# Two cross-attention layers with cos-sin and quantised feed-forward blocks

A Trainium2 kernel in raw Bass, and a series of changes to it. Each change is traced through the code, then its result is given.

The kernel runs a LoRA cross-attention layer, a cos-sin feed-forward block and a rotary cross-attention layer over 32 batches each, then a quantised feed-forward block, holding the residual `x_res` in SBUF. Every engine runs its own program of steps with sixteen slots; `due` places the operation of batch n at step n minus the first number of its `PLACE` entry, in the slot given by the second. Scores and their transposes go through PSUM banks, the scalar engine takes the exponentials into `prob`, and the attention output is copied from `eo` to the two `osb` buffers. The `dn` DMA gathers the softmax denominators into `den`, the `mg` DMAs merge the two halves of `osb`, and `rs` and `rb` spread the reciprocals through DRAM. Within a block this kernel orders one engine or DMA against another by semaphore counts.

## The inputs

The reference program's inputs, by name, type and shape:

~~~text
x: float32 [32, 256, 256]
ctx_1024: float32 [32, 256, 256]
L0_xattn_Wq: float32 [256, 256]
L0_xattn_bq: float32 [256]
L0_xattn_Aq: float32 [256, 16]
L0_xattn_Bq: float32 [16, 256]
L0_xattn_Wk: float32 [256, 256]
L0_xattn_bk: float32 [256]
L0_xattn_Ak: float32 [256, 16]
L0_xattn_Bk: float32 [16, 256]
L0_xattn_Wv: float32 [256, 256]
L0_xattn_bv: float32 [256]
L0_xattn_Av: float32 [256, 16]
L0_xattn_Bv: float32 [16, 256]
L0_xattn_Wo: float32 [256, 256]
L0_xattn_bo: float32 [256]
L0_xattn_Ao: float32 [256, 16]
L0_xattn_Bo: float32 [16, 256]
L0_ffn_theta: float32 [256, 256]
L0_ffn_phi: float32 [256, 256]
L0_ffn_theta_noise: float32 [256, 256]
L0_ffn_phi_noise: float32 [256, 256]
L1_xattn_Wq: float32 [256, 256]
L1_xattn_bq: float32 [256]
L1_xattn_Wk: float32 [256, 256]
L1_xattn_bk: float32 [256]
L1_xattn_Wv: float32 [256, 256]
L1_xattn_bv: float32 [256]
L1_xattn_Wo: float32 [256, 256]
L1_xattn_bo: float32 [256]
L1_ffn_W_in: float32 [256, 1024]
L1_ffn_b_in: float32 [1024]
L1_ffn_W_out: float32 [1024, 256]
L1_ffn_b_out: float32 [256]
~~~

## The kernel

This version passes the check below. Parts that the changes do not touch are left out, as marked.

~~~python
from contextlib import ExitStack
from dataclasses import dataclass
import numpy as np
import concourse.bass as bass
from concourse import mybir
F32 = mybir.dt.float32
F32R = mybir.dt.float32r
ALU = mybir.AluOpType
ACT = mybir.ActivationFunctionType
AX = mybir.AxisListType
B, S, D = 32, 256, 256
H, HD = 16, 16
RANK = 16
DFF = 1024
P = 128
KT = D // P
NT = S // P
TILES = B * NT
FT = DFF // P
HT = H // KT
SLOT = 32
CHUNK = 512
CT = CHUNK // P
NCH = B * S // CHUNK
LORA_SCALE = 2.0
EPS = 1e-5
MAGIC = 1.5 * 2.0 ** 23
TWO_PI = 2 * np.pi
ROWS = 3 * HD
HJ = HT // 2
VS = HD + 1
MR = 2 * HJ * KT * NT
def after(eng, sem, value):
    if not (isinstance(value, int) and value <= 0):
        eng.wait_ge(sem, value)
def waits(eng, passed, *counts):
    for sem, value in counts:
        after(eng, sem, value)
    eng.sem_inc(passed, 1)
class Core:
    def __init__(self, nc, ctx):
        self.nc, self.ctx = nc, ctx
        self.passed = ctx.enter_context(nc.semaphore("passed"))
    def sb(self, ctx, name, shape, dt=F32):
        return ctx.enter_context(self.nc.sbuf_tensor(name, shape, dt))
    def ps(self, ctx, name, shape):
        return ctx.enter_context(self.nc.psum_tensor(name, shape, F32))
    def sems(self, prefix, names):
        return {n: self.ctx.enter_context(self.nc.semaphore(f"{prefix}_{n}")) for n in names.split()}
PLACE = (
    {"xn": (3, 11), "xT": (4, 12), "xTh": (4, 12), "xTl": (4, 12), "q0": (3, 3), "q1": (3, 5), "ctx": (4, 13),
     "ch": (1, 2), "cl": (1, 6), "cs": (2, 6), "k0": (3, 15), "k1": (3, 15), "v0": (2, 12), "v1": (2, 12),
     "ve": (2, 15), "ke": (3, 15), "qe": (3, 10), "hh": (1, 11), "hl": (1, 12), "st0": (2, 15), "st1": (1, 3),
     "ms0": (1, 7), "mT0": (1, 9), "me0": (1, 8), "ml0": (1, 15), "pv00": (0, 10), "pv01": (0, 14),
     "pe0": (0, 14), "ms1": (1, 15), "mT1": (0, 1), "me1": (0, 1), "ml1": (0, 6), "pv10": (0, 15),
     "pv11": (0, 15), "pe1": (-1, 1), "dn": (-1, 3), "mg": (-1, 7), "rd": (-1, 12), "rs": (-2, 2),
     "rb": (-2, 6), "ym": (-4, 0), "yh": (-4, 1), "yl": (-4, 7), "o0": (-3, 1), "o1": (-3, 7), "xa": (-3, 15),
     "bn": (-4, 13), "ag": (-4, 13)},
    {"xn": (4, 8), "xT": (4, 13), "xTh": (4, 13), "xTl": (4, 15), "q0": (3, 1), "q1": (3, 7), "ctx": (2, 7),
     "k0": (3, 7), "k1": (3, 7), "v0": (2, 13), "v1": (2, 15), "ve": (2, 15), "ke": (3, 9), "qe": (3, 6),
     "rot": (2, 13), "rb1": (3, 10), "rb2": (3, 13), "rb3": (2, 0), "hh": (2, 3), "hl": (2, 0), "st0": (1, 12),
     "st1": (0, 4), "ms0": (1, 7), "mT0": (1, 11), "me0": (1, 11), "ml0": (-1, 0), "pv00": (0, 9),
     "pv01": (0, 11), "pe0": (0, 14), "ms1": (1, 15), "mT1": (0, 1), "me1": (0, 0), "ml1": (-1, 10),
     "pv10": (0, 15), "pv11": (0, 15), "pe1": (-1, 0), "dn": (-1, 2), "mg": (-1, 6), "rd": (-1, 7),
     "rs": (-3, 2), "rb": (-3, 9), "ym": (-2, 2), "yh": (-2, 11), "yl": (-2, 8), "o0": (-2, 15), "o1": (-3, 5),
     "xa": (-3, 9), "bn": (-3, 15), "ag": (-3, 15), "ex": (-3, 13)},
)
BANK = (
    {"xT": 0, "q": 0, "k": 0, "v": 2, "mT0": 2, "mT1": 2, "o": 1},
    {"xT": 0, "q": 1, "k": 2, "v": 1, "mT0": 1, "mT1": 2, "o": 0},
)
HELD = (
    {"xT": (("q", 1), ("k", 2), ("xT", 1)), "q": (("k", 1), ("xT", 0), ("q", 1)),
     "k": (("xT", -1), ("q", 0), ("k", 1)), "v": (("mT0", 1), ("mT1", 2), ("v", 1)),
     "mT0": (("mT1", 1), ("v", 0), ("mT0", 1)), "mT1": (("v", -1), ("mT0", 0), ("mT1", 1)), "o": (("o", 1),)},
    {"xT": (("o", 7), ("xT", 1)), "q": (("v", 2), ("mT0", 3), ("q", 1)), "k": (("mT1", 3), ("k", 1)),
     "v": (("mT0", 1), ("q", -1), ("v", 1)), "mT0": (("q", -2), ("v", 0), ("mT0", 1)),
     "mT1": (("k", -2), ("mT1", 1)), "o": (("xT", -6), ("o", 1))},
)
@dataclass
class Stage:
    first: int
    end: int
    begin: tuple
    program: tuple
    pieces: tuple
    loaded: tuple
class Shared:
    def __init__(self, core, ctx):
        def sb(name, shape, dt=F32):
            return core.sb(ctx, f"L_{name}", shape, dt)
        def ps(name, shape):
            return core.ps(ctx, f"L_{name}", shape)
        self.qst = [sb(f"qst{j}", [P, HJ, KT, S], F32R) for j in range(2)]
        self.kst = [sb(f"kst{j}", [P, HJ, KT, S], F32R) for j in range(2)]
        self.prob = [sb(f"prob{j}", [P, NT, HJ, KT, S]) for j in range(2)]
        self.vext = [sb(f"vext{j}", [P, NT, H * VS]) for j in range(3)]
        self.whl = {n: sb(f"w{n}", [P, 2, KT, D], F32R) for n in "qkvo"}
        self.cT = [sb(f"cT{j}", [P, 2, KT, S], F32R) for j in range(2)]
        self.xn = sb("xn", [P, NT, D])
        self.xT = sb("xT", [P, 2, KT, S], F32R)
        self.hl = sb("hl", [P, 4, KT, S], F32R)
        self.osb = [sb(f"osb{j}", [P, 2, KT, S]) for j in range(2)]
        self.yT = sb("yT", [P, KT, S])
        self.yhl = sb("yhl", [P, 2, KT, S], F32R)
        self.rb = sb("rb", [P, KT, S])
        self.negm = sb("negm", [P, 2, 2, MR // 2])
        self.mhi = sb("mhi", [MR, P], F32R)
        self.mT = [sb(f"mT{c}", [MR, P], F32R) for c in range(2)]
        self.less_high = sb("less_high", [MR, 1])
        self.den = sb("den", [P, 32])
        self.rden = sb("rden", [P, 32])
        self.bqk = sb("bqk", [P, 2, KT])
        self.bvc = sb("bvc", [P, KT])
        self.bo = sb("bo", [P, D])
        self.bohl = sb("bohl", [P, D], F32R)
        self.pick = sb("pick", [P, P], F32R)
        self.bst = sb("bst", [P, 16, 6])
        self.mvt = sb("mvt", [P, 16, 2])
        self.kq = sb("kq", [P, 2, KT, S])
        self.kqr = sb("kqr", [P, 2, KT, S])
        self.cs = sb("cs", [P, 2, S])
        self.f_rstd, self.f_nmr = sb("f_rstd", [P, TILES]), sb("f_nmr", [P, TILES])
        self.s_bank = ps("s_bank", [P, 2, KT, S])
        self.t_bank = ps("t_bank", [P, 2, KT, S])
        self.eo = ps("eo", [P, KT, S])
        self.misc = [ps(f"misc{j}", [P, KT, S]) for j in range(3)]
def attention(core, layer, sem, f_sem, tiles, w, x_res, stats, extent, consts, src, scratch):
    nc = core.nc
    rope = layer == 1
    qst, kst, prob, vext, whl = tiles.qst, tiles.kst, tiles.prob, tiles.vext, tiles.whl
    NC = 2 if rope else 1
    cT, xn, xT, hl, osb, yT, yhl, rb = tiles.cT, tiles.xn, tiles.xT, tiles.hl, tiles.osb, tiles.yT, tiles.yhl, tiles.rb
    negm, mhi, mT, less_high, den, rden = tiles.negm, tiles.mhi, tiles.mT, tiles.less_high, tiles.den, tiles.rden
    bqk, bvc, bo, bohl, pick, bst, mvt = tiles.bqk, tiles.bvc, tiles.bo, tiles.bohl, tiles.pick, tiles.bst, tiles.mvt
    kq, kqr, cs = tiles.kq, tiles.kqr, tiles.cs
# ... lines 137 to 140 left out
    ones = prob[1][32:34, 0, :, :, :]
    bvx = osb[0][:, 0, :, 0:P]
    KQ_HIGH, KQ_LOW = hl[:, 0:4:2, :, :], hl[:, 1:4:2, :, :]
    nmr, rstd = stats[:, :, 0], stats[:, :, 1]
    s_bank = [tiles.s_bank[:, j, :, :] for j in range(2)]
    t_bank = [tiles.t_bank[:, j, :, :] for j in range(2)]
    eo, misc = tiles.eo, tiles.misc
    bank = {n: misc[j] for n, j in BANK[layer].items()}
    ident, eps = consts["ident"], consts["eps"]
    r_dram, c_dram = scratch["r"], scratch["c"]
    lo, hi = B * layer, B * (layer + 1)
    sem = dict(sem, **core.sems(f"L{layer}", "b_load w_load rstd ones_set bvx ones0 pe_bo bo whl_q whl_k whl_v whl_o"
                                + (" rot prod sum" if rope else " lora lora_w less v_set eo_set pick high_c"
                                   " x_load0 x_load1 x_load2 x_load3 x_load4 ident")))
    place = PLACE[layer]
    first, end = lo - max(a for a, _ in place.values()), hi - min(a for a, _ in place.values())
    def on(n):
        return lo <= n < hi
    def due(op, i, k):
        ahead, slot = place[op]
        return [i + ahead] if slot == k and on(i + ahead) else []
    biases = 16 * (4 if rope else 3)
    weights = 16 * 4 * (1 if rope else 3)
    lora_banks = (misc[0], misc[1], s_bank[0], s_bank[1])
    LOADED = (0, 8, 22, 36, 50, TILES)
    def ready(n):
        return 3 * ((n - lo) // 8 + 1) if rope else 3 if 2 * n < LOADED[1] else 6
    def sync_begin(sp):
        if rope:
            sp.wait_ge(sem["pe_pv"], 4 * lo)
            sp.wait_ge(sem["act_q"], lo)
            sp.wait_ge(sem["act_k"], lo)
            sp.wait_ge(sem["c_store"], 16 * lo)
        else:
            xt = src["x"].rearrange("b (t p) f -> p (b t) f", p=P)
            sp.dma_start(x_res[:, 0:LOADED[1], :], xt[:, 0:LOADED[1], :]).then_inc(sem["x_load0"], 16)
            sp.dma_start(ident[:, :], src["ident"]).then_inc(sem["ident"], 16)
        for n in "qkvo":
            if not rope:
                sp.dma_start(lora_a[n], w[f"A{n}T"]).then_inc(sem["w_load"], 16)
                sp.dma_start(lora_b[n], w[f"B{n}"]).then_inc(sem["w_load"], 16)
            sp.dma_start(raw[n], w[f"W{n}"].rearrange("(k p) o -> p k o", p=P)).then_inc(sem["w_load"], 16)
        sp.dma_start(bqk[:, :, :], w["bqk"]).then_inc(sem["b_load"], 16)
        sp.dma_start(bvc[:, :], w["bv"]).then_inc(sem["b_load"], 16)
        sp.dma_start(bo[:, :], w["bo"].rearrange("(a n) -> a n", a=1).to_broadcast([P, D])).then_inc(sem["b_load"], 16)
        if rope:
            sp.dma_start(cs[:, :, :], src["rope"]).then_inc(sem["b_load"], 16)
    def sync_rest_of_x(sp):
        xt = src["x"].rearrange("b (t p) f -> p (b t) f", p=P)
        for j in range(1, 5):
            sp.dma_start(x_res[:, LOADED[j]:LOADED[j + 1], :], xt[:, LOADED[j]:LOADED[j + 1], :]).then_inc(sem[f"x_load{j}"], 16)
    def sync_program(sp):
        def all_ones():
            sp.wait_ge(sem["ones_set"], 1)
            for buf in kst:
                for u in range(2):
                    sp.dma_start(buf[64 * u + ROWS:64 * u + ROWS + 2, :, :, :].bitcast(F32), ones).then_inc(sem["ones0"], 16)
        def stack(n, h):
            u = n % 2 ^ h
            for dst, parts in ((kst[n % 2], (0, 0, 1)), (qst[n % 2], (2, 3, 2))):
                for c, part in enumerate(parts):
                    sp.dma_start(dst[64 * u + c:64 * u + ROWS:3, :, :, :].bitcast(F32), hl[h::2, part, :, :].bitcast(F32)).then_inc(sem[f"stack{h}"], 16)
        def maxima(n, h):
            u = n % 2 ^ h
            sp.wait_ge(sem["dve_mT"], 2 * n + h + 1)
            sp.dma_start(qst[n % 2][64 * u + ROWS:64 * u + ROWS + 2, :, :, :].bitcast(F32), mT[h][:, :].bitcast(F32)).then_inc(sem[f"m_load{h}"], 16)
        def step(i):
            for k in range(16):
                for h in range(2):
                    for n in due(f"ml{h}", i, k):
                        maxima(n, h)
                for n in due("rs", i, k):
                    sp.wait_ge(sem["dve_rd"], n + 1)
                    after(sp, sem["r_load"], 16 * n)
                    sp.dma_start(r_dram.rearrange("(p n) -> p n", p=P), rden[:, :]).then_inc(sem["r_store"], 16)
                for n in due("rb", i, k):
                    sp.wait_ge(sem["r_store"], 16 * (n + 1))
                    after(sp, sem["pool_y"], n)
                    sp.dma_start(rb[:, :, :], r_dram.rearrange("(h a n) -> h a n", h=8, a=1).to_broadcast([8, HD, KT * S])).then_inc(sem["r_load"], 16)
                for h in range(2):
                    for n in due(f"st{h}", i, k):
                        sp.wait_ge(sem["pool_low"], n + 1)
                        after(sp, sem["pe_t"], 16 * (n - 2) + 8 * h + 8)
                        after(sp, sem[f"stack{h}"], 96 * n)
                        if rope and n <= lo + 1:
                            sp.wait_ge(f_sem["pe_mm"], B)
                            sp.wait_ge(f_sem["dve_x"], B)
                        stack(n, h)
                        if n == lo and h == 0:
                            all_ones()
                for n in due("ctx", i, k):
                    if rope:
                        after(sp, sem["pe_v"], max(n - 1, lo))
                        after(sp, sem["pe_k"], max(n - 1, lo))
                        after(sp, sem["ctx_load"], 16 * n)
                        sp.dma_start(cT[n % 2][:, :, :, :].bitcast(F32), c_dram[n - lo]).then_inc(sem["ctx_load"], 16)
                    else:
                        after(sp, sem["pool_c"], n - 1)
                        after(sp, sem["ctx_load"], 16 * n)
                        sp.dma_start(ctx_in[n % 2], src["ctxT"][n - lo]).then_inc(sem["ctx_load"], 16)
                if not rope:
                    for n in due("cs", i, k):
                        sp.wait_ge(sem["pool_c"], n + 1)
                        sp.dma_start(c_dram[n - lo], cT[0][:, :, :, :].bitcast(F32)).then_inc(sem["c_store"], 16)
                else:
                    for n in due("rot", i, k):
                        sp.wait_ge(sem["act_k"], n + 1)
                        sp.wait_ge(sem["act_q"], n + 1)
                        after(sp, sem["sum"], n - lo)
                        for h in range(2):
                            sp.dma_start(kqr[64 * h:64 * (h + 1), :, :, :], kq[64 * (1 - h):64 * (2 - h), :, :, :]).then_inc(sem["rot"], 16)
        return step
    def high_low(eng, n, of):
        eng.tensor_copy(whl[n][:, 0, :, :], of).then_inc(sem[f"whl_{n}"], 1)
        eng.wait_ge(sem[f"whl_{n}"], 1)
        eng.tensor_tensor(whl[n][:, 1, :, :], of, whl[n][:, 0, :, :].bitcast(F32), ALU.subtract).then_inc(sem[f"whl_{n}"], 1)
    def gpsimd_begin(pool):
        if rope:
            pool.wait_ge(sem["pe_pv"], 4 * lo)
            pool.wait_ge(sem["pool_yl"], lo)
        pool.memset(ones, 1.0).then_inc(sem["ones_set"], 1)
        pool.wait_ge(sem["ones_set"], 1)
        if not rope:
            for buf in vext:
                ins = pool.memset(buf[:, :, HD::VS], 1.0)
            ins.then_inc(sem["v_set"], 1)
            pool.memset(pick[:, :].bitcast(F32), 0.0).then_inc(sem["pick"], 1)
            pool.wait_ge(sem["pick"], 1)
            for row in (0, 32):
                pool.memset(pick[row:row + 1, :].bitcast(F32), 1.0).then_inc(sem["pick"], 1)
            pool.wait_ge(sem["pick"], 3)
        else:
            pool.wait_ge(sem["pe_o"], lo)
        pool.memset(bohl[:, :].bitcast(F32), 0.0).then_inc(sem["bo"], 1)
        pool.wait_ge(sem["b_load"], biases)
        pool.tensor_copy(bvx, bvc[:, :].unsqueeze(2).to_broadcast([P, KT, P])).then_inc(sem["bvx"], 1)
        if rope:
            pool.wait_ge(sem["w_load"], weights)
            for n in "qkvo":
                high_low(pool, n, raw[n])
        else:
            for j, n in enumerate("vo"):
                pool.wait_ge(sem["lora_w"], j + 1)
                high_low(pool, n, raw[n])
    def gpsimd_program(pool):
        def times(n, tile, c):
            pool.wait_ge(sem["rot"], 32 * (n - lo + 1))
            flat = tile[:, :, :, :].rearrange("p c t q -> p (c t) q")
            pool.tensor_tensor(flat, flat, cs[:, c, :].unsqueeze(1).to_broadcast([P, 2 * KT, S]), ALU.mult).then_inc(sem["prod"], 1)
        def step(i):
            for k in range(16):
# ... lines 292 to 299 left out
                for n in due("ym", i, k):
                    pool.wait_ge(sem["r_load"], 16 * (n + 1))
                    pool.wait_ge(sem["merge"], 64 * (n + 1))
                    after(pool, sem["pool_yl"], n)
                    pool.tensor_tensor(yT[:, :, :], osb[n % 2][:, 0, :, :], rb[:, :, :], ALU.mult).then_inc(sem["pool_y"], 1)
                if not rope:
                    for n in due("yh", i, k):
# ... lines 307 to 362 left out
    def tensor_program(pe):
        TERMS = ((0, 0), (0, 1), (1, 0))
# ... lines 365 to 377 left out
        def project(x, f, act):
            for j, (k, cw, ca) in enumerate((k, cw, ca) for cw, ca in TERMS for k in range(KT)):
                mm = pe.matmul(bank[x][:, f, :], whl[x][:, cw, k, P * f:P * (f + 1)], act[:, ca, k, :], start=j == 0, stop=j == 5)
            return mm
        def project_rows(x, t, act):
            if x == "o":
                pe.matmul(bank[x][:, t, :], pick[:, :], bohl[:, :], start=True, stop=False)
            for j, (k, cw, ca) in enumerate((k, cw, ca) for cw, ca in TERMS for k in range(KT)):
                mm = pe.matmul(bank[x][:, t, :], act[:, ca, k, P * t:P * (t + 1)], whl[x][:, cw, k, :], start=j == 0 and x != "o", stop=j == 5)
            return mm
# ... lines 388 to 419 left out
        def step(i):
            for k in range(16):
# ... lines 422 to 441 left out
                    pe.wait_ge(sem["dve_xT"], n + 1)
                    project("q", 0, xT)
                for n in due("q1", i, k):
                    project("q", 1, xT).then_inc(sem["pe_q"], 1)
                for n in due("k0", i, k):
                    read_out("k", n)
                    if rope:
                        pe.wait_ge(sem["ctx_load"], 16 * (n + 1))
                    else:
                        pe.wait_ge(sem["pool_c"], n + 1)
                    project("k", 0, cT[n % NC])
                for n in due("k1", i, k):
                    project("k", 1, cT[n % NC]).then_inc(sem["pe_k"], 1)
                for n in due("v0", i, k):
                    read_out("v", n)
                    if rope:
                        pe.wait_ge(sem["ctx_load"], 16 * (n + 1))
                    else:
                        pe.wait_ge(sem["pool_c"], n + 1)
                    project_rows("v", 0, cT[n % NC])
                for n in due("v1", i, k):
                    project_rows("v", 1, cT[n % NC]).then_inc(sem["pe_v"], 1)
                for n in due("o0", i, k):
                    read_out("o", n)
                    pe.wait_ge(sem["pool_yl"], n + 1)
                    project_rows("o", 0, yhl)
                for n in due("o1", i, k):
                    project_rows("o", 1, yhl).then_inc(sem["pe_o"], 1)
                for h in range(2):
                    for t in range(KT):
                        for n in due(f"pv{h}{t}", i, k):
                            if t == 0:
                                pe.wait_ge(sem["act_p"], 16 * n + 8 * (h + 1))
                                pe.wait_ge(sem["act_v"], n + 1)
                                after(pe, sem["act_eo"], 2 * n + h)
                                if n == 0 and h == 0:
                                    pe.wait_ge(sem["eo_set"], 1)
                            for kt in range(NT):
                                for j in range(HJ):
                                    head = HT * t + HJ * h + j
                                    mm = pe.matmul(eo[SLOT * j:SLOT * j + VS, t, :], vext[n % 3][:, kt, VS * head:VS * (head + 1)],
                                                   prob[h][:, kt, j, t, :], start=kt == 0, stop=kt == NT - 1)
                            mm.then_inc(sem["pe_pv"], 1)
        return step
    def scalar_root(act, rows):
        act.activation(rstd[:, rows], rstd[:, rows], ACT.Sqrt, bias=eps[:, :]).then_inc(sem["rstd"], 1)
    def scalar_begin(act):
        if not rope:
            act.wait_ge(sem["x_stats"], 1)
            scalar_root(act, slice(0, LOADED[1]))
            act.wait_ge(sem["v_set"], 1)
        act.wait_ge(sem["b_load"], biases)
    def scalar_program(act):
        def step(i):
            for k in range(16):
                if on(i):
                    h, j, kt = k // 8, k % 8 // 2, k % 2
                    act.wait_ge(sem["pe_t"], 16 * i + k + 1)
                    if k % 8 == 0:
                        after(act, sem["pe_pv"], 4 * (i - 1) + 2 * h + 2)
                    act.activation(prob[h][:, kt, j, :, :], t_bank[k % 2][:, :, :], ACT.Exp, scale=HD ** -0.5).then_inc(sem["act_p"], 1)
                for h in range(2):
                    for n in due(f"ms{h}", i, k):
                        act.wait_ge(sem["dve_s"], 16 * n + 8 * (h + 1))
                        after(act, sem["pe_mT"], 2 * (n - 1) + h + 1)
                        act.activation(negm[:, h, 1, :], negm[:, h, 0, :], ACT.Copy).then_inc(sem["act_m"], 1)
                for h in range(2):
                    for n in due(f"pe{h}", i, k):
                        act.wait_ge(sem["pe_pv"], 4 * n + 2 * h + 2)
                        after(act, sem["pool_y"], n - 1)
                        act.activation(osb[n % 2][:, h, :, :], eo[:, :, :], ACT.Copy).then_inc(sem["act_eo"], 1)
                for n in due("dn", i, k):
                    act.wait_ge(sem["act_eo"], 2 * n + 2)
                    after(act, sem["dve_rd"], n)
                    act.dma_start(den[:, :], osb[n % 2][HD:P:32, :, :, :]).then_inc(sem["den_load"], 16)
                for n in due("mg", i, k):
                    act.wait_ge(sem["den_load"], 16 * (n + 1))
                    after(act, sem["merge"], 64 * n)
                    for g in range(4):
                        act.dma_start(osb[n % 2][32 * g + HD:32 * (g + 1), 0, :, :],
                                     osb[n % 2][32 * g:32 * g + HD, 1, :, :]).then_inc(sem["merge"], 16)
                for n in due("xTh", i, k):
                    act.wait_ge(sem["pe_xT"], n + 1)
                    after(act, sem["pe_q"], n)
                    act.activation(xT[:, 0, :, :], bank["xT"][:, :, :], ACT.Copy).then_inc(sem["act_xT"], 1)
                for c, x in enumerate("kq"):
                    for n in due(f"{x}e", i, k):
                        act.wait_ge(sem[f"pe_{x}"], n + 1)
                        after(act, sem["pool_low"], n)
                        for f in range(KT):
                            ins = act.activation(kq[:, c, f, :], bank[x][:, f, :], ACT.Identity, bias=bqk[:, 1 - c, f:f + 1])
                        ins.then_inc(sem[f"act_{x}"], 1)
                for n in due("ve", i, k):
                    act.wait_ge(sem["pe_v"], n + 1)
                    after(act, sem["pe_pv"], 4 * (n - 2))
                    act.activation(vext[n % 3][:, :, :].rearrange("p t (h s) -> p t h s", s=VS)[:, :, :, 0:HD],
                                   bank["v"][:, :, :].rearrange("p t (h d) -> p t h d", d=HD), ACT.Copy).then_inc(sem["act_v"], 1)
                if rope:
                    for n in due("hh", i, k):
                        act.wait_ge(sem["sum"], n - lo + 1)
                        for h in range(2):
                            after(act, sem[f"stack{h}"], 96 * n)
                        act.activation(KQ_HIGH, kq[:, :, :, :], ACT.Copy).then_inc(sem["high_kq"], 1)
                    for n in due("yh", i, k):
                        act.wait_ge(sem["pool_y"], n + 1)
                        after(act, sem["pe_o"], n)
                        act.activation(yhl[:, 0, :, :], yT[:, :, :], ACT.Copy).then_inc(sem["high_y"], 1)
        return step
    def vector_statistics(dve, j):
        dve.wait_ge(sem[f"x_load{j}"], 16)
        count = LOADED[j + 1] - LOADED[j]
        after(dve, sem["x_stats"], j)
        for t in range(count):
            ins = dve.bn_stats(bst[:, t, :], x_res[:, LOADED[j] + t, :])
        ins.then_inc(sem["x_bn"], 1)
        dve.wait_ge(sem["x_bn"], j + 1)
        for t in range(count):
            ins = dve.bn_aggr(mvt[:, t, :], bst[:, t, :])
        ins.then_inc(sem["x_ag"], 1)
        dve.wait_ge(sem["x_ag"], j + 1)
        dve.tensor_copy(stats[:, LOADED[j]:LOADED[j + 1], :], mvt[:, 0:count, :]).then_inc(sem["x_stats"], 1)
    def vector_inverse(dve, group, rows):
        dve.wait_ge(sem["rstd"], 3 * group + 1)
        dve.reciprocal(rstd[:, rows], rstd[:, rows]).then_inc(sem["rstd"], 1)
        dve.wait_ge(sem["rstd"], 3 * group + 2)
        dve.scalar_tensor_tensor(out=nmr[:, rows], in0=nmr[:, rows], scalar=-1.0, in1=rstd[:, rows],
                                 op0=ALU.mult, op1=ALU.mult).then_inc(sem["rstd"], 1)
    def vector_begin(dve):
        if not rope:
            dve.memset(eo[:, :, :], 0.0).then_inc(sem["eo_set"], 1)
            vector_statistics(dve, 0)
            vector_inverse(dve, 0, slice(0, LOADED[1]))
            dve.wait_ge(sem["ident"], 16)
            dve.tensor_reduce(less_high[:, :], ident[0:MR, MR // 2:MR], AX.X, ALU.add, negate=True).then_inc(sem["less"], 1)
            dve.wait_ge(sem["less"], 1)
            dve.wait_ge(sem["w_load"], weights)
            for j, n in enumerate("voqk"):
                dve.wait_ge(sem["lora"], 4)
                dve.scalar_tensor_tensor(out=raw[n], in0=lora_banks["qkvo".index(n)][:, :, :], scalar=LORA_SCALE, in1=raw[n],
                                         op0=ALU.mult, op1=ALU.add).then_inc(sem["lora_w"], 1)
            for j, n in enumerate("qk"):
                dve.wait_ge(sem["lora_w"], j + 3)
                high_low(dve, n, raw[n])
        dve.wait_ge(sem["b_load"], biases)
        dve.wait_ge(sem["pe_bo"], 1)
        dve.wait_ge(sem["bo"], 1)
        dve.tensor_tensor(bo[:, :], misc[0][:, 0, :], bo[:, :], ALU.add).then_inc(sem["bo"], 1)
        dve.wait_ge(sem["bo"], 2)
        for row in (0, 32):
            ins = dve.tensor_copy(bohl[row:row + 1, :], bo[row:row + 1, :])
        ins.then_inc(sem["bo"], 1)
        dve.wait_ge(sem["bo"], 3)
        dve.tensor_tensor(bohl[32:33, :], bo[32:33, :], bohl[32:33, :].bitcast(F32), ALU.subtract).then_inc(sem["bo"], 1)
    def vector_program(dve):
        def step(i, slot=-1, piece=None):
            for k in range(16):
# ... lines 598 to 615 left out
                for n in due("xTl", i, k):
                    dve.wait_ge(sem["act_xT"], n + 1)
                    dve.tensor_tensor(xT[:, 1, :, :], bank["xT"][:, :, :], xT[:, 0, :, :].bitcast(F32), ALU.subtract).then_inc(sem["dve_xT"], 1)
                for n in due("rd", i, k):
                    dve.wait_ge(sem["den_load"], 16 * (n + 1))
                    after(dve, sem["r_store"], 16 * n)
                    dve.reciprocal(rden[:, :], den[:, :]).then_inc(sem["dve_rd"], 1)
                for n in due("xa", i, k):
                    dve.wait_ge(sem["pe_o"], n + 1)
# ... lines 625 to 647 left out
def cos_sin_ffn(sem, l_sem, tiles, x_res, stats, consts, src):
    def flat(tile):
        return tile[:, :, :, :].rearrange("p j t s -> p (j t s)")
# ... lines 651 to 666 left out
    def sync_begin(sp):
        sp.wait_ge(l_sem["pool_low"], B)
        sp.wait_ge(l_sem["pool_c"], B)
        for j, (a, b) in enumerate((("theta", "theta_noise"), ("phi", "phi_noise"))):
            sp.dma_start(ang[:, :, j, :], src[a].rearrange("(k p) o -> p k o", p=P)).then_inc(sem["load"], 16)
            sp.dma_start(noise[:, :, j, :], src[b].rearrange("(k p) o -> p k o", p=P)).then_inc(sem["load"], 16)
# ... lines 673 to 690 left out
    def scalar_angles(act):
        act.wait_ge(sem["cs"], 1)
        for j in range(2):
            act.activation(cs[:, :, D * j:D * (j + 1)], ang[:, :, j, :], ACT.Sin).then_inc(sem["cs"], 1)
    def vector_parts(dve):
        dve.wait_ge(sem["cs"], 3)
        dve.wait_ge(l_sem["pe_t"], 16 * (B - 1))
        dve.tensor_copy(cshl[:, 0, :, :], cs).then_inc(sem["cs"], 1)
        dve.wait_ge(sem["cs"], 4)
        dve.tensor_tensor(cshl[:, 1, :, :], cs, cshl[:, 0, :, :].bitcast(F32), ALU.subtract).then_inc(sem["cs"], 1)
    def vector_variance(dve, g):
        dve.wait_ge(l_sem["dve_st"], (B - 4, B)[g])
        dve.tensor_copy(rstd[:, groups[g]], stats[:, groups[g], 1]).then_inc(sem["rstd"], 1)
    def scalar_root(act, g):
        act.wait_ge(sem["rstd"], 4 * g + 1)
        act.activation(rstd[:, groups[g]], rstd[:, groups[g]], ACT.Sqrt, bias=eps[:, :]).then_inc(sem["rstd"], 1)
    def vector_inverse(dve, g):
        dve.wait_ge(sem["rstd"], 4 * g + 2)
        dve.reciprocal(rstd[:, groups[g]], rstd[:, groups[g]]).then_inc(sem["rstd"], 1)
        dve.wait_ge(sem["rstd"], 4 * g + 3)
        dve.scalar_tensor_tensor(out=nmr[:, groups[g]], in0=stats[:, groups[g], 0], scalar=-1.0, in1=rstd[:, groups[g]],
                                 op0=ALU.mult, op1=ALU.mult).then_inc(sem["rstd"], 1)
    def tensor_program(pe):
        def step(i):
            n, q = i + 1, (i + 1) % 2
            if n < B:
                pe.wait_ge(sem["act_xn"], n + 1)
                if n == 0:
                    pe.wait_ge(l_sem["act_eo"], 2 * B)
                after(pe, sem["dve_xT"], n)
                for k in range(KT):
# ... lines 722 to 740 left out
        def normalise(n):
            act.wait_ge(sem["rstd"], 4 if 2 * n < early else 8)
            if n == 0:
                act.wait_ge(l_sem["pe_pv"], 4 * B - 2)
            after(act, sem["pe_xT"], n - 1)
            for t in range(NT):
                tile = slice(2 * n + t, 2 * n + t + 1)
                ins = act.activation(xn[n % 2][:, t, :], x_res[:, 2 * n + t, :], ACT.Identity, bias=nmr[:, tile], scale=rstd[:, tile])
            ins.then_inc(sem["act_xn"], 1)
# ... lines 750 to 795 left out
def two_pi_parts():
    rest, parts = TWO_PI, []
    for bits in (9, 11):
        unit = 2.0 ** (np.floor(np.log2(rest)) + 1 - bits)
        part = float(np.floor(rest / unit) * unit)
        parts.append(part)
        rest -= part
    return parts + [float(np.float32(rest))]
def quantised_in(core, x_res, stats, extent, consts, scales, src, hidden):
    nc = core.nc
    RED = bass.bass_isa.ReduceOp
    with ExitStack() as ctx:
        def sb(name, shape, dt=F32):
            return core.sb(ctx, f"G0_{name}", shape, dt)
# ... lines 810 to 826 left out
        W_STEPS = 15
        def drive(eng, step):
            step(-1, 1)
            step(0, 0)
            step(1, 1)
            with eng.Fori(1, (NCH - 2) // 2) as r:
                step(2 * r, 0)
                step(2 * r + 1, 1)
            step(NCH - 2, 0)
            step(NCH - 1, 1)
        def stages(i):
            return (i + 1 < NCH, i >= 0) if isinstance(i, int) else (True, True)
# ... lines 839 to 843 left out
            def step(i, q):
                _, b_on = stages(i)
                if b_on:
                    for half in range(2):
                        sp.wait_ge(sem["act_h"], FT * i + 4 * (half + 1))
                        sp.dma_start(hidden[bass.ds(i, 1), :, 4 * half:4 * half + 4, :].rearrange("a p f n -> p (a f) n"),
                                     hid[q][:, 4 * half:4 * half + 4, :]).then_inc(sem[f"store{q}"], 16)
# ... lines 851 to 902 left out
            def normalise(n, q, t):
                if t == 0:
                    after(act, sem["dve_xq"], n - 1)
                tile = bass.ds(CT * n + t, 1)
                ins = act.activation(xn[q][:, t, :], x_res[:, tile, :], ACT.Identity, bias=nmr[:, tile],
                                     scale=rstd[:, tile])
                if t == CT - 1:
                    ins.then_inc(sem["act_xn"], 1)
# ... lines 911 to 935 left out
            def chain(ins):
                nonlocal count
                count += 1
                ins.then_inc(sem["dve"], 1)
                dve.wait_ge(sem["dve"], count)
# ... lines 941 to 998 left out
def quantised_out(core, x_res, consts, scales, src, hidden, out):
    nc = core.nc
    LOADS, HF = 3, FT // 2
    HALVES = 2 * NCH
    with ExitStack() as ctx:
        def sb(name, shape, dt=F32):
            return core.sb(ctx, f"G1_{name}", shape, dt)
# ... lines 1006 to 1014 left out
        def half_of(m):
            return hid[m // 2 % LOADS][:, HF * (m % 2):HF * (m % 2 + 1), :]
        def on_pool(m):
            return 3 - m % 2
# ... lines 1019 to 1021 left out
            def load(m):
                i, half = m // 2, m % 2
                b = i % LOADS
                after(sp, sem[f"h_load{b}"], 32 * (i // LOADS) + 16 * half)
                sp.dma_start(half_of(m), hidden[i, :, HF * half:HF * (half + 1), :]).then_inc(sem[f"h_load{b}"], 16)
# ... lines 1027 to 1040 left out
            def high(m):
                act.wait_ge(sem["pool_hs"], m + 1)
                act.wait_ge(sem["dve_hs"], m + 1)
                after(act, sem["pe_mm"], HF * (m - 1))
                act.activation(hhl[m % 2][:, 0, :, :], half_of(m), ACT.Copy).then_inc(sem["act_hi"], 1)
# ... lines 1046 to 1053 left out
        def _(pool):
            pool.wait_ge(sem["dve"], 6)
            for m in range(HALVES):
                pool.wait_ge(sem["act_q"], m + 1)
                for j in range(on_pool(m)):
                    f = HF * (m % 2) + j
                    ins = pool.tensor_scalar(half_of(m)[:, j, :], half_of(m)[:, j, :], -MAGIC, winv[:, f:f + 1], ALU.add, ALU.mult)
                ins.then_inc(sem["pool_hs"], 1)
# ... lines 1062 to 1064 left out
            def chain(ins):
                nonlocal count
                count += 1
                ins.then_inc(sem["dve"], 1)
                dve.wait_ge(sem["dve"], count)
# ... lines 1070 to 1079 left out
            def back(m):
                dve.wait_ge(sem["act_q"], m + 1)
                for j in range(on_pool(m), HF):
                    f = HF * (m % 2) + j
                    ins = dve.tensor_scalar(half_of(m)[:, j, :], half_of(m)[:, j, :], -MAGIC, winv[:, f:f + 1], ALU.add, ALU.mult)
                ins.then_inc(sem["dve_hs"], 1)
            def low(m):
                dve.wait_ge(sem["act_hi"], m + 1)
                dve.tensor_tensor(hhl[m % 2][:, 1, :, :], half_of(m), hhl[m % 2][:, 0, :, :].bitcast(F32), ALU.subtract).then_inc(sem["dve_lo"], 1)
            def sums(i):
                for t in range(CT):
                    if t == 0:
                        dve.wait_ge(sem["pe_mm"], FT * (i + 1))
                        after(dve, sem[f"store{i % 2}"], 16 * (i // 2))
                    dve.scalar_tensor_tensor(out=res[i % 2][:, t, :], in0=acc[i % 2][t][:, 0:D], scalar=scales[:, 1:2],
                                             in1=x_res[:, CT * i + t, :], op0=ALU.mult, op1=ALU.add).then_inc(sem["dve_out"], 1)
# ... lines 1096 to 1118 left out
def transformer(nc, a, out):
    with ExitStack() as ctx:
# ... lines 1121 to 1130 left out
        }
        sem = core.sems("L", "const_set x_stats x_bn x_ag pool_c ctx_load c_store stack0 stack1 m_load0 m_load1 den_load r_store r_load merge "
                        "pe_xT pe_q pe_k pe_v pe_s pe_t pe_pv pe_mT pe_o "
                        "act_m act_xT act_q act_k act_v act_p act_eo "
                        "dve_xT dve_s dve_mh dve_mT dve_rd dve_x dve_bn dve_st "
                        "pool_xn pool_y pool_yl pool_low high_kq high_y")
        f_sem = core.sems("F0", "load ang cs rstd act_xn pe_xT act_xT dve_xT pe_mm act_sq dve_add act_mag dve_x dve_bn dve_st")
        c_scratch = nc.dram_tensor("c_scratch", [B, P, 2, KT, S], F32).ap()
        with ExitStack() as shared:
            tiles = Shared(core, shared)
            l0, l1 = (attention(core, layer, sem, f_sem, tiles, {n[3:]: ap for n, ap in a.items() if n.startswith(f"L{layer}_")},
                                x_res, stats, extent, consts, a,
                                {"r": nc.dram_tensor(f"r_scratch{layer}", [H * S], F32).ap(), "c": c_scratch}) for layer in range(2))
# ... lines 1144 to 1151 left out
            DRAIN = {B: -1, B + 1: 1}
            HEAD = {i: 14 + 6 * (i - l1.first) for i in range(l1.first, last)}
            BEGIN, EIGHT = 10, 8
            def drains(j):
                return [i for i in range(B, l0.end) if DRAIN.get(i, 3) == j]
            def heads(j):
                return [i for i, at in HEAD.items() if at == j]
            def roots(j):
                return [g for g in range(B // EIGHT) if EIGHT * (g + 1) + 1 == j]
            block = shared.enter_context(nc.Block())
            @block.sync
            def _(sp):
                l0_step, l1_step = l0.program[0](sp), l1.program[0](sp)
                l0.begin[0](sp)
                for i in range(l0.first, l0.end):
                    if i == last:
                        f0.begin[0](sp)
                    l0_step(i)
                    if i == l0.first + 1:
                        sync_rest_of_x(sp)
                l1.begin[0](sp)
                for i in range(l1.first, l1.end):
                    l1_step(i)
            @block.gpsimd
            def _(pool):
                l0_step, l1_step = l0.program[1](pool), l1.program[1](pool)
                l0.begin[1](pool)
                for i in range(l0.first, l0.end):
                    l0_step(i)
                l1.begin[1](pool)
                for i in range(l1.first, l1.end):
                    l1_step(i)
# ... lines 1184 to 1261 left out
        hidden = nc.dram_tensor("hidden_scratch", [NCH, P, FT, CHUNK], F32).ap()
        quantised_in(core, x_res, stats, extent, consts, scales, a, hidden)
        quantised_out(core, x_res, consts, scales, a, hidden, out)
def shape_constants():
    f = np.float32
    inv_freq = f(1.0) / np.power(f(10000.0), np.arange(0, HD, 2, dtype=f) / f(HD)).astype(f)
    freqs = np.arange(S, dtype=f)[:, None] * inv_freq[None, :]
    emb = np.concatenate((freqs, freqs), -1).T
    sign = np.where(np.arange(HD) < HD // 2, -1, 1).astype(f)[:, None]
    return {
        "ident": np.eye(P, dtype=f),
        "rope": np.ascontiguousarray(np.stack([np.repeat(np.cos(emb).astype(f), HT, 0),
                                               np.repeat(np.sin(emb).astype(f) * sign, HT, 0)], 1)),
    }
def kernel(**inputs):
    import concourse.bacc as bacc
    from concourse.bass_utils import run_bass_kernel_spmd
    def get(name):
        return np.ascontiguousarray(np.asarray(inputs[name]))
    def columns(v):
        return np.ascontiguousarray(v.reshape(-1, P).T)
    a = {"x": get("x")}
    a["ctxT"] = np.ascontiguousarray(get("ctx_1024").reshape(B, S, KT, P).transpose(0, 3, 2, 1))
    for n in "qkvo":
# ... lines 1286 to 1288 left out
        a[f"L1_W{n}"] = np.ascontiguousarray(get(f"L1_xattn_W{n}").T)
    heads = np.arange(D).reshape(KT, 2, HT // 2, HD)
    qk_cols = heads.transpose(0, 3, 2, 1).reshape(-1)
    o_rows = heads.transpose(0, 2, 1, 3).reshape(-1)
# ... lines 1293 to 1311 left out
    aps = {n: nc.dram_tensor(f"in_{n}", v.shape, mybir.dt.from_np(v.dtype), kind="ExternalInput").ap() for n, v in a.items()}
    out = nc.dram_tensor("out_0", (B, S, D), F32, kind="ExternalOutput").ap()
# ... lines 1314 to 1317 left out
~~~

## The check

Each version is built for the chip and then run in the instruction-level simulator with its race detector on. The run must end, and the outputs must be finite and agree with the reference within bounds. A version can fail by a data race (a PSUM bank conflict among them), a semaphore race, a deadlock, NaN or inf, wrong values, a read of memory that it has not written, or a refusal by the build. The simulator fills memory that was never written with NaN and refuses most reads of bytes that still belong to an earlier tile.

## Change 1, to the kernel above

~~~diff
--- before.py
+++ after.py
@@ -61,7 +61,7 @@
      "rot": (2, 13), "rb1": (3, 10), "rb2": (3, 13), "rb3": (2, 0), "hh": (2, 3), "hl": (2, 0), "st0": (1, 12),
      "st1": (0, 4), "ms0": (1, 7), "mT0": (1, 11), "me0": (1, 11), "ml0": (-1, 0), "pv00": (0, 9),
      "pv01": (0, 11), "pe0": (0, 14), "ms1": (1, 15), "mT1": (0, 1), "me1": (0, 0), "ml1": (-1, 10),
-     "pv10": (0, 15), "pv11": (0, 15), "pe1": (-1, 0), "dn": (-1, 2), "mg": (-1, 6), "rd": (-1, 7),
+     "pv10": (0, 15), "pv11": (0, 15), "pe1": (-1, 0), "dn": (-2, 9), "mg": (-3, 5), "rd": (-1, 7),
      "rs": (-3, 2), "rb": (-3, 9), "ym": (-2, 2), "yh": (-2, 11), "yl": (-2, 8), "o0": (-2, 15), "o1": (-3, 5),
      "xa": (-3, 9), "bn": (-3, 15), "ag": (-3, 15), "ex": (-3, 13)},
 )
@@ -209,6 +209,16 @@
                 for h in range(2):
                     for n in due(f"ml{h}", i, k):
                         maxima(n, h)
+                for n in due("dn", i, k):
+                    sp.wait_ge(sem["act_eo"], 2 * n + 2)
+                    after(sp, sem["dve_rd"], n)
+                    sp.dma_start(den[:, :], osb[n % 2][HD:P:32, :, :, :]).then_inc(sem["den_load"], 16)
+                for n in due("mg", i, k):
+                    sp.wait_ge(sem["den_load"], 16 * (n + 1))
+                    after(sp, sem["merge"], 64 * n)
+                    for g in range(4):
+                        sp.dma_start(osb[n % 2][32 * g + HD:32 * (g + 1), 0, :, :],
+                                     osb[n % 2][32 * g:32 * g + HD, 1, :, :]).then_inc(sem["merge"], 16)
                 for n in due("rs", i, k):
                     sp.wait_ge(sem["dve_rd"], n + 1)
                     after(sp, sem["r_load"], 16 * n)
@@ -510,16 +520,6 @@
                         act.wait_ge(sem["pe_pv"], 4 * n + 2 * h + 2)
                         after(act, sem["pool_y"], n - 1)
                         act.activation(osb[n % 2][:, h, :, :], eo[:, :, :], ACT.Copy).then_inc(sem["act_eo"], 1)
-                for n in due("dn", i, k):
-                    act.wait_ge(sem["act_eo"], 2 * n + 2)
-                    after(act, sem["dve_rd"], n)
-                    act.dma_start(den[:, :], osb[n % 2][HD:P:32, :, :, :]).then_inc(sem["den_load"], 16)
-                for n in due("mg", i, k):
-                    act.wait_ge(sem["den_load"], 16 * (n + 1))
-                    after(act, sem["merge"], 64 * n)
-                    for g in range(4):
-                        act.dma_start(osb[n % 2][32 * g + HD:32 * (g + 1), 0, :, :],
-                                     osb[n % 2][32 * g:32 * g + HD, 1, :, :]).then_inc(sem["merge"], 16)
                 for n in due("xTh", i, k):
                     act.wait_ge(sem["pe_xT"], n + 1)
                     after(act, sem["pe_q"], n)
~~~

The change moves the `dn` and `mg` DMAs from the scalar queue to the sync queue for both layers and gives them later slots in layer 1's `PLACE`. Two things are to be checked: whether every `act_eo` count that sync awaits at `dn` is reachable without a `maxima` DMA queued behind it, and whether the waits on `act_eo`, `den_load` and `dve_rd` order all accesses to `osb` and `den`.

In layer 0 sync issues `maxima(n, 0)` at step n-1 slot 15, `maxima(n, 1)` at step n slot 6 and `dn` at step n+1 slot 3. In layer 1 the two `maxima` stand at step n+1, slots 0 and 10, and `dn` at step n+2 slot 9. There `act_eo` 2n+2 comes from `pe1`, scalar step n+1 slot 0. Before it, `hh` of batch n+2 awaits `stack1` 96(n+2), completed by `st1` at sync step n+1 slot 4; `pool_y` n-1 needs `mg` and `rb` of batch n-2, sync step n+1 slots 5 and 9. The Exp in that slot needs `maxima(n+1, 0)`, sync step n+2 slot 0. All precede `dn`, so the count is reachable. `rd` of batch n, which holds the vector engine at step n+1 slot 7, does not block sync: the layer's vector counts that sync awaits ahead of `dn` go up to `dve_mT` 2n+3, with `me0` at vector step n slot 11, and `dve_rd` n.

`den` is read by `rd` after `den_load` 16(n+1) and rewritten only after `dve_rd`. `dn` reads `osb` after both copies of the batch. `mg` overwrites rows 16, 48, 80 and 112 of half 0 after `den_load`. `ym` awaits `merge` 64(n+1), four times 16, and `pe0` of batch n+2 awaits `pool_y` n+1. Each access is ordered by a count.

Verdict: it passes the check.

Result: the version passed the check.

## Change 2, on top of change 1

~~~diff
--- before.py
+++ after.py
@@ -53,7 +53,7 @@
      "ve": (2, 15), "ke": (3, 15), "qe": (3, 10), "hh": (1, 11), "hl": (1, 12), "st0": (2, 15), "st1": (1, 3),
      "ms0": (1, 7), "mT0": (1, 9), "me0": (1, 8), "ml0": (1, 15), "pv00": (0, 10), "pv01": (0, 14),
      "pe0": (0, 14), "ms1": (1, 15), "mT1": (0, 1), "me1": (0, 1), "ml1": (0, 6), "pv10": (0, 15),
-     "pv11": (0, 15), "pe1": (-1, 1), "dn": (-1, 3), "mg": (-1, 7), "rd": (-1, 12), "rs": (-2, 2),
+     "pv11": (0, 15), "pe1": (-1, 1), "dn": (-1, 8), "mg": (-2, 4), "rd": (-1, 12), "rs": (-2, 2),
      "rb": (-2, 6), "ym": (-4, 0), "yh": (-4, 1), "yl": (-4, 7), "o0": (-3, 1), "o1": (-3, 7), "xa": (-3, 15),
      "bn": (-4, 13), "ag": (-4, 13)},
     {"xn": (4, 8), "xT": (4, 13), "xTh": (4, 13), "xTl": (4, 15), "q0": (3, 1), "q1": (3, 7), "ctx": (2, 7),
@@ -61,7 +61,7 @@
      "rot": (2, 13), "rb1": (3, 10), "rb2": (3, 13), "rb3": (2, 0), "hh": (2, 3), "hl": (2, 0), "st0": (1, 12),
      "st1": (0, 4), "ms0": (1, 7), "mT0": (1, 11), "me0": (1, 11), "ml0": (-1, 0), "pv00": (0, 9),
      "pv01": (0, 11), "pe0": (0, 14), "ms1": (1, 15), "mT1": (0, 1), "me1": (0, 0), "ml1": (-1, 10),
-     "pv10": (0, 15), "pv11": (0, 15), "pe1": (-1, 0), "dn": (-2, 9), "mg": (-3, 5), "rd": (-1, 7),
+     "pv10": (0, 15), "pv11": (0, 15), "pe1": (-1, 0), "dn": (-1, 2), "mg": (-1, 6), "rd": (-1, 7),
      "rs": (-3, 2), "rb": (-3, 9), "ym": (-2, 2), "yh": (-2, 11), "yl": (-2, 8), "o0": (-2, 15), "o1": (-3, 5),
      "xa": (-3, 9), "bn": (-3, 15), "ag": (-3, 15), "ex": (-3, 13)},
 )
~~~

With `dn` and `mg` on the sync queue, the change moves them to later slots in layer 0's `PLACE` and to earlier slots in layer 1's. Two things are to be checked: whether layer 1's `act_eo` wait at `dn` is satisfiable without the `maxima` DMAs that sync issues after it, and whether layer 0's `mg` is issued before anything sync awaits depends on its `merge`.

In layer 1 `dn` of batch 32 is now at sync step 33 slot 2 and awaits `act_eo` 66. That count comes from `pe1` of batch 32 at scalar step 33 slot 0. Before it, at scalar step 32 slot 3, `hh` of batch 34 awaits `stack1` 96 × 34 = 3264, so that `hl` is free. One `stack` call starts six DMAs of 16, hence 3264 requires `stack(33, 1)`, which `st1` places at sync step 33 slot 4, two slots behind `dn`.

Sync waits for the scalar engine, and the scalar engine waits for a DMA queued behind sync's wait. The Exps of slots 0 to 3 have run, so `act_p` rests at 516 and the tensor engine stops as well. `maxima(32, 1)`, at slot 10, is also behind `dn`; the Exps of half 1 start at slot 8, so `hh` is met first.

In layer 0 `mg` of batch n is at sync step n+2 slot 4. Sync waits that depend on it, `merge` 64(n+1) at `mg` and `pool_y` n+1 at `rb` of batch n+1 among them, begin at step n+3 slot 4, so that place holds.

Verdict: it deadlocks.

Result: the version deadlocked.

~~~text
DeadlockException: Deadlock detected!
simulate(): machine quiescent with 38 timeline(s) still parked — deadlock:
  core 0 I-11956: parked on DeviceAcquire { device: Engine { engine: PE, component: WAIT_STAGE }, role: OTHER, parts: DeviceParts { mask: 65535, mode: 0 } }
  core 0 I-11956: parked on SemWait { wait: SyncWait { sync_type: semaphore, id: 130, ant_name: Some("L_act_p"), wait_mode: sem_ge_imm, wait_value: Some(517), wait_reg: None }, receive_overhead_ns: 29 }
  core 0 I-11957: parked on DeviceAcquire { device: Engine { engine: PE, component: WAIT_STAGE }, role: OTHER, parts: DeviceParts { mask: 65535, mode: 0 } }
  core 0 I-11958: parked on DeviceAcquire { device: Engine { engine: PE, component: WAIT_STAGE }, role: OTHER, parts: DeviceParts { mask: 65535, mode: 0 } }
[cut]
~~~

## Change 3, on top of change 1

~~~diff
--- before.py
+++ after.py
@@ -53,7 +53,7 @@
      "ve": (2, 15), "ke": (3, 15), "qe": (3, 10), "hh": (1, 11), "hl": (1, 12), "st0": (2, 15), "st1": (1, 3),
      "ms0": (1, 7), "mT0": (1, 9), "me0": (1, 8), "ml0": (1, 15), "pv00": (0, 10), "pv01": (0, 14),
      "pe0": (0, 14), "ms1": (1, 15), "mT1": (0, 1), "me1": (0, 1), "ml1": (0, 6), "pv10": (0, 15),
-     "pv11": (0, 15), "pe1": (-1, 1), "dn": (-1, 3), "mg": (-1, 7), "rd": (-1, 12), "rs": (-2, 2),
+     "pv11": (0, 15), "pe1": (-1, 1), "dn": (-1, 8), "mg": (-2, 4), "rd": (-1, 12), "rs": (-2, 2),
      "rb": (-2, 6), "ym": (-4, 0), "yh": (-4, 1), "yl": (-4, 7), "o0": (-3, 1), "o1": (-3, 7), "xa": (-3, 15),
      "bn": (-4, 13), "ag": (-4, 13)},
     {"xn": (4, 8), "xT": (4, 13), "xTh": (4, 13), "xTl": (4, 15), "q0": (3, 1), "q1": (3, 7), "ctx": (2, 7),
~~~

With `dn` and `mg` on the sync queue, the change moves both to later slots in layer 0's `PLACE` and leaves layer 1's slots alone. Two things are to be checked: whether sync can reach layer 0's `dn` while the vector engine waits for `den_load` at `rd`, and whether `mg` is issued before the scalar engine's reuse of `osb` needs the `pool_y` count behind `merge`.

In layer 0 `dn` of batch n is at sync step n+1 slot 8, and `rd` at vector step n+1 slot 12. Ahead of `dn`, `maxima(n+1, 1)` at slot 6 awaits `dve_mT` 2n+4, for which `me1` stands at vector step n+1 slot 1, and `rs` of batch n-1 awaits `dve_rd` n from the previous `rd`. `dn` itself awaits `act_eo` 2n+2 from scalar step n+1 slot 1; the `maxima` for batch n and for half 0 of batch n+1 left sync by step n slot 15. Nothing here sits behind `rd`, so sync reaches `dn`.

`pe0` of batch n+2, scalar step n+2 slot 14, awaits `pool_y` n+1, and its `ym` awaits `merge` 64(n+1) and `r_load` 16(n+1). Sync issues `mg` at step n+2 slot 4 and `rb` at slot 6. In between `dn` and `mg` it awaits, besides counts of its own earlier DMAs, `pool_c` n+4, `pool_low` n+4, `dve_mT` 2n+5, `dve_rd` n+1, released by this `dn`, and `pe_t` 16n+32, which is batch n+1. None needs `pe0` of batch n+2, so the reuse of `osb` is served.

Verdict: it passes the check.

Result: the version passed the check.
